# A change to a kernel

A Trainium2 kernel in Tile. Each change is traced through the code before it is run; then its result is given, and at the end why.

## The inputs

From the reference program:

~~~python
kernel_name = 'mk_adj_resnorm_d4_adj_512_239d31'
~~~

The reference program's inputs, by name, type and shape:

~~~text
x: float32 [3327, 512]
adj: int32 [3327, 3327]
L0_gnn_W: float32 [8, 512, 64]
L0_gnn_a1: float32 [8, 64]
L0_gnn_a2: float32 [8, 64]
L1_gnn_W_self: float32 [512, 512]
L1_gnn_b_self: float32 [512]
L1_gnn_W_nb: float32 [512, 512]
L1_gnn_b_nb: float32 [512]
L1_gnn_W_comb: float32 [1024, 512]
L1_gnn_b_comb: float32 [512]
L2_gnn_W_nb: float32 [512, 512]
L2_gnn_b_nb: float32 [512]
L2_gnn_W_line: float32 [512, 512]
L2_gnn_b_line: float32 [512]
L3_gnn_W: float32 [4, 128, 128]
L3_gnn_a: float32 [4, 256]
~~~

## The kernel

This version passes the check below. Parts that the changes do not touch are left out, as marked.

~~~python
from contextlib import ExitStack
import concourse.bass as bass
import concourse.tile as tile
from concourse import mybir
from concourse.masks import make_identity
from concourse._compat import with_exitstack
F32 = mybir.dt.float32
BF16 = mybir.dt.bfloat16
FP8 = mybir.dt.float8e4
F32R = mybir.dt.float32r
I32 = mybir.dt.int32
I8 = mybir.dt.int8
# ... lines 13 to 19 left out
DRAM = bass.MemoryType.DRAM
P = 128
# ... lines 22 to 48 left out
):
    nc = tc.nc
    N, D = x.shape
    NB = (N + P - 1) // P
    NP = NB * P
    LAST = N - (NB - 1) * P
    DC = D // P
    def row(src, n, rows=P):
        return bass.AP(tensor=src.tensor, offset=src.offset, ap=[[0, rows], [1, n]])
    const = ctx.enter_context(tc.tile_pool(name="const", bufs=1))
    dram = ctx.enter_context(tc.tile_pool(name="dram", bufs=1, space=DRAM))
# ... lines 60 to 120 left out
        for c0 in range(0, n, P):
# ... lines 122 to 127 left out
    def gat(lname, src, dst, H, OUT, load_weights, first):
        FUSED = OUT < P
        M = OUT + 1 if FUSED else OUT
        HM = H * M
        with ExitStack() as lay:
# ... lines 133 to 144 left out
            with tc.tile_pool(name=lname + "pw", bufs=1) as wp, \
                    tc.tile_pool(name=lname + "px", bufs=3) as xp, \
                    tc.tile_pool(name=lname + "pp", bufs=2, space=PSUM) as ps:
# ... lines 148 to 154 left out
                for b in range(NB):
# ... lines 156 to 160 left out
                    xt = xp.tile([P, DC, P], F32, name="xt")
# ... lines 162 to 166 left out
                    for c in range(DC):
                        nc.tensor.matmul(pf, xt[:, c, :], wa[:, c, :], start=c == 0, stop=c == DC - 1)
                    nc.vector.tensor_copy(f[:, :, b], pf)
                    if first:
                        wb = xp.tile([P, H, M], F32, name="wb")
                        nc.vector.tensor_copy(wb[:, :, :OUT], pw)
                        if FUSED:
                            nc.gpsimd.memset(wb[:, :, OUT:M], 1.0)
# ... lines 175 to 179 left out
            with ExitStack() as pa:
                one = pa.enter_context(tc.tile_pool(name=lname + "a1", bufs=1))
                two = pa.enter_context(tc.tile_pool(name=lname + "a2", bufs=2))
                ps = pa.enter_context(tc.tile_pool(name=lname + "ap", bufs=4, space=PSUM))
# ... lines 184 to 186 left out
                for b in range(NB):
                    ab = two.tile([P, NP], I32, name="ab")
                    load_adj(ab, b)
                    mneg = one.tile([P, NP], BF16, name="mneg", bufs=1 if first else 2)
                    if first:
# ... lines 192 to 202 left out
                        for q0 in range(0, NB, 8):
# ... lines 204 to 207 left out
                            nc.scalar.activation(ct[:, q0 * P:(q0 + n) * P],
                                                 pc[:, :n, :].rearrange("p q i -> p (q i)"),
                                                 AF.Identity, bias=minus1)
# ... lines 211 to 217 left out
            with tc.tile_pool(name=lname + "s", bufs=2) as sp, \
                    tc.tile_pool(name=lname + "sp", bufs=2, space=PSUM) as ps:
# ... lines 220 to 224 left out
                columns_to_rows(ps, sp, uv_d, uv.rearrange("p h s b -> p (h s b)"), H * 2 * NB)
                if first:
                    cols = sp.tile([P, 3, NB], F32, name="cols")
                    nc.vector.tensor_scalar(cols[:, 0, :], deg, 0.0, None, ALU.is_equal)
# ... lines 229 to 232 left out
                    columns_to_rows(ps, sp, rows_d, cols.rearrange("p s b -> p (s b)"), 3 * NB)
            with ExitStack() as pm:
                one = pm.enter_context(tc.tile_pool(name=lname + "m1", bufs=1))
                two = pm.enter_context(tc.tile_pool(name=lname + "m2", bufs=2))
                tp = pm.enter_context(tc.tile_pool(name=lname + "mt", bufs=4))
                fin = pm.enter_context(tc.tile_pool(name=lname + "mf", bufs=2))
# ... lines 239 to 244 left out
                with tc.tile_pool(name=lname + "cp", bufs=1, space=PSUM) as ps:
# ... lines 246 to 252 left out
                ps = pm.enter_context(tc.tile_pool(name=lname + "mp", bufs=2, space=PSUM))
                G = 512 // M
                for b0, nb in chunks(7):
                    W = nb * P
# ... lines 257 to 262 left out
                    for h in range(H):
# ... lines 264 to 268 left out
                        if not FUSED:
                            den = ps.tile([1, 2, 512], F32, name="den", bufs=1)
                        for j in range(NB):
                            t = tp.tile([P, 7 * P], F32, name="t")
                            tw = t[:, :W]
                            t3 = tw.rearrange("p (b i) -> p b i", i=P)
                            nc.scalar.activation(tw, ur[:, 1, :W], AF.Identity, bias=af2[:, h, j:j + 1])
                            nc.vector.scalar_tensor_tensor(tw, ur[:, 0, :W], f[:, H + h, j:j + 1], tw,
                                                           ALU.add, ALU.max)
                            nc.vector.scalar_tensor_tensor(t3, cc[:, :nb, j, :], BIG, t3, ALU.mult, ALU.min)
                            nc.scalar.activation(tw, tw, AF.Exp)
                            for s in range(2):
                                nc.tensor.matmul(acc[:M, s, :hw], wh[:, j, h * M:(h + 1) * M],
# ... lines 282 to 286 left out
                        for s in range(2):
                            nc.tensor.matmul(acc[:M, s, :hw], colsum[:, h * M:(h + 1) * M],
                                             empty[:, s * hw:(s + 1) * hw], start=False, stop=True)
                        ot = two.tile([P, 7 * P], F32, name="ot")
                        nc.scalar.copy(ot[:M, :W].rearrange("p (s i) -> p s i", s=2), acc[:M, :, :hw])
                        rden = two.tile([P, 7, 1], F32, name="rden")
                        if not FUSED:
# ... lines 294 to 297 left out
                            nc.scalar.copy(dr[:, :W].rearrange("p (s i) -> p s i", s=2), den[:, :, :hw])
# ... lines 299 to 302 left out
                        for q0 in range(0, nb, G):
                            n = min(G, nb - q0)
                            pt = ps.tile([P, G, M], F32, name="pt", tag="tr")
                            for q in range(n):
                                nc.tensor.transpose(pt[:, q, :], ot[:M, (q0 + q) * P:(q0 + q + 1) * P],
                                                    ident[:M, :M])
                            if FUSED:
                                nc.vector.reciprocal(rden[:, q0:q0 + n], pt[:, :n, OUT:M])
                            nc.vector.tensor_mul(hb[:, q0:q0 + n, h, :], pt[:, :n, :OUT],
                                                 rden[:, q0:q0 + n].to_broadcast([P, n, OUT]))
                    for q in range(nb):
# ... lines 314 to 322 left out
                        layernorm_store(fin, e, b0 + q, dst)
    def aggregate(lname, src, dst, edge, rrow, load_weights, dense):
        with ExitStack() as lay:
            one = lay.enter_context(tc.tile_pool(name=lname + "1", bufs=1))
            two = lay.enter_context(tc.tile_pool(name=lname + "2", bufs=2))
            three = lay.enter_context(tc.tile_pool(name=lname + "3", bufs=3))
            fin = lay.enter_context(tc.tile_pool(name=lname + "f", bufs=2))
            pa = lay.enter_context(tc.tile_pool(name=lname + "pa", bufs=1, space=PSUM))
            ps = lay.enter_context(tc.tile_pool(name=lname + "ps", bufs=2, space=PSUM))
# ... lines 332 to 335 left out
            for b0, nb in chunks(4):
                W = nb * P
# ... lines 338 to 349 left out
                at = two.tile([P, DC, 4 * P], F32, name="at")
                for c in range(DC):
                    nc.vector.tensor_mul(at[:, c, :W], acc[:, c, :W], rr[:, :W])
                xt = two.tile([P, DC, 4 * P], F32, name="xt")
                for c in range(DC):
# ... lines 355 to 357 left out
                    nc.scalar.copy(xt[:, c, :W], pt[:, :W])
                dense(one, fin, ps, weights, b0, nb, at, xt, xr, dst)
    def transposed_weight(one, two, ps, src, name):
        wt = one.tile([P, DC, D], F32, name=name)
        raw = two.tile([P, DC, D], F32, name="raw", bufs=1)
        nc.sync.dma_start(raw, src.rearrange("(c p) d -> p c d", p=P))
        for c in range(DC):
# ... lines 365 to 367 left out
            nc.scalar.copy(wt[:, c, :], pt)
        return wt
    def l0_weights(wp, xp):
        H, _, OUT = l0_w.shape
# ... lines 372 to 375 left out
        for s, src in enumerate((l0_a1, l0_a2)):
# ... lines 377 to 381 left out
    def l1_weights(one, two, ps):
        ws = one.tile([P, DC, D], F32, name="ws")
        nc.sync.dma_start(ws, l1_w_self.rearrange("(c p) o -> p c o", p=P))
        wn = one.tile([P, DC, D], F32, name="wn")
        nc.sync.dma_start(wn, l1_w_nb.rearrange("(c p) o -> p c o", p=P))
# ... lines 387 to 394 left out
        return ws, wn, wc, bc, bs
    def l1_dense(one, fin, ps, weights, b0, nb, at, xt, xr, dst):
        ws, wn, wc, bc, bs = weights
        W = nb * P
        comb = one.tile([P, 2 * DC, 4 * P], F32, name="comb")
        for s, (w, v) in enumerate(((ws, xt), (wn, at))):
            for o in range(DC):
# ... lines 402 to 405 left out
                nc.scalar.activation(comb[:, s * DC + o, :W], pt[:, :W], AF.Identity, bias=bs[:, s, o:o + 1])
        for q in range(nb):
# ... lines 408 to 414 left out
            layernorm_store(fin, y, b0 + q, dst)
# ... lines 416 to 418 left out
    def l2_weights(one, two, ps):
        wn = transposed_weight(one, two, ps, l2_w_nb, "wn")
# ... lines 421 to 425 left out
        return wn, wl, bn, bl
    def l2_dense(one, fin, ps, weights, b0, nb, at, xt, xr, dst):
        wn, wl, bn, bl = weights
        for q in range(nb):
            z = []
            for name, w, bias, v in (("xj", wn, bn, at), ("xi", wl, bl, xt)):
# ... lines 432 to 438 left out
                z.append(zz)
# ... lines 440 to 442 left out
            layernorm_store(fin, y, b0 + q, dst)
    aggregate("l2", xs_d[1], xs_d[2], l2_edge, 2, l2_weights, l2_dense)
    def l3_weights(wp, xp):
        H, K, OUT = l3_w.shape
# ... lines 447 to 457 left out
        for c in range(4):
            for s in range(4):
                part, at = table[c][s]
                nc.vector.tensor_copy(w[:, c, :, s * Q:(s + 1) * Q], part[:, :, at, :])
# ... lines 462 to 472 left out
GROUP = 4
SPAN = 10
LATE = 10
DENSE0 = 12
DENSE = 2
AHEAD = 2
# ... lines 479 to 485 stand in the diff
        self.cuts, self.room, self.K, self.rounds, self.at = cuts, room, K, rounds, at
        L = self.L = -(-room // P)
        self.idx = pool.tile([P, L], U32, name=f"idx{name}")
        self.dst = pool.tile([P, L], BF16, name=f"dst{name}")
        self.nmid = pool.tile([P, 1], F32, name=f"nmid{name}")
    def places(self, c):
        return min(P, self.room - c * P)
class Banks:
    def __init__(self, rest, **pools):
        self.rest, self.pools, self.shared = rest, pools, {}
    def tile(self, *args, **kw):
        tag = kw.pop("tag", kw["name"])
        tag = self.shared.get(tag, tag)
        return self.pools.get(tag, self.rest).tile(*args, tag=tag, **kw)
class Ring:
    def __init__(self, width, *tiles):
        self.parts = [t[:, :t.shape[1] // width * width].rearrange("p (n w) -> p n w", w=width) for t in tiles]
        self.part, self.at, self.live = 0, 0, []
    def ahead(self):
        return self.parts[self.part].shape[1] - self.at
    def take(self, g):
        if self.at + g > self.parts[self.part].shape[1]:
            self.part, self.at = (self.part + 1) % len(self.parts), 0
        part, at = self.part, self.at
        self.at += g
        assert all(part != q or at + g <= a or a + n <= at for q, a, n in self.live)
        self.live.append((part, at, g))
        return self.parts[part][:, at:at + g, :]
    def done(self):
        self.live.pop(0)
class Stages:
    def __init__(self):
        self.live = []
    def add(self, stages):
        self.live.append(stages)
    def step(self):
        for stages in list(self.live):
            if next(stages, self) is self:
# ... lines 524 to 529 left out
def sparse_path(ctx, tc, flag_i, x, adj, l0_w, l0_a1, l0_a2, l1_w_self, l1_b_self, l1_w_nb, l1_b_nb,
                l1_w_comb, l1_b_comb, l2_w_nb, l2_b_nb, l2_w_line, l2_b_line, l3_w, l3_a, out):
    nc = tc.nc
    N, D = x.shape
    NB = (N + P - 1) // P
    NP = NB * P
    LAST = N - (NB - 1) * P
    DC = D // P
    HW = NP // 2
    assert LAST == P - 1 and NB % 2 == 0
    def row(src, n, rows=P):
        return bass.AP(tensor=src.tensor, offset=src.offset, ap=[[0, rows], [1, n]])
    def pool_in(lay, name, bufs=1, **kw):
        return lay.enter_context(tc.tile_pool(name=name, bufs=bufs, reuse_waits="tile", **kw))
    const = pool_in(ctx, "s_const")
    dram = ctx.enter_context(tc.tile_pool(name="s_dram", bufs=1, space=DRAM))
    keep = pool_in(ctx, "s_keep")
    order = [*range(1, FIRST + 1), 0, *range(FIRST + 1, NB)]
    lists = []
    for b in range(NB):
        parts = HEAVY if b == 0 else ((0, SEGMENTS[b], CAPS[b], SLOTS[b], SEGMENTS[b], 1),)
        total = parts[-1][1]
        lists.append([])
        for q, (s0, s1, room, K, n, rounds) in enumerate(parts):
            cuts = [int(NP * ((s0 + (s1 - s0) * s / n) / total) ** 2) // 2 * 2 for s in range(n + 1)]
            cuts = [c for i, c in enumerate(cuts) if i in (0, n) or c >= 8 * rounds]
            lists[b].append(EdgeList(keep, f"{b}_{q}", cuts, room, K, rounds, sum(map(len, lists)) - 0))
    NL = sum(map(len, lists))
# ... lines 558 to 581 left out
    lane1 = iota("lane1", P, BF16, 1, 1, 0)
# ... lines 583 to 590 left out
    before = const.tile([P, P], BF16, name="before")
# ... lines 592 to 601 left out
        nc.gpsimd.memset(dl[:, 0, 0:1], 0.5)
        nc.gpsimd.memset(dl[0:1, 0, 0:1], 0.5 + P / 2)
        nc.gpsimd.memset(dl[:, 1, 0:1], 0.0)
    point5 = const.tile([P, 1], F32, name="point5")
    nc.gpsimd.memset(point5, 0.5)
    H0, _, OUT0 = l0_w.shape
# ... lines 608 to 616 stand in the diff
    def store(dst_d, b, t, shift=0):
        for p0, p1 in rows_of(b):
            nc.sync.dma_start(dst_d[shift + b * P + p0:shift + b * P + p1, :], t[p0:p1])
    def load(t, src_d, b):
        if b == NB - 1:
            nc.gpsimd.memset(t[96:P, :], 0.0)
        for p0, p1 in rows_of(b):
            nc.sync.dma_start(t[p0:p1], src_d[b * P + p0:b * P + p1, :])
    def transposed(pool, ps, src, xsum=None, b=0):
# ... lines 626 to 628 left out
        xt = pool.tile([P, DC, P], F32, name="xt")
        if xsum is None:
            nc.scalar.copy(xt, pt)
            return xt
        n = LAST if b == NB - 1 else P
        for c in range(DC):
            nc.scalar.activation(xt[:, c, :n], pt[:, c, :n], AF.Identity, accum_out=xsum[:, c, b:b + 1])
        if n < P:
            nc.scalar.copy(xt[:, :, n:], pt[:, :, n:])
        return xt
    def times(ps, xt, w):
        po = ps.tile([P, D], F32, name="po")
        for c in range(DC):
            nc.tensor.matmul(po, xt[:, c, :], w[:, c], start=c == 0, stop=c == DC - 1)
        return po
# ... lines 644 to 649 left out
    def rstd(fin, mv):
        for _ in range(AHEAD):
# ... lines 652 to 675 left out
    def pieces(t3, t, src=None):
        src = t if src is None else src
        nc.scalar.copy(t3[:, 0], src)
        yield
        nc.vector.tensor_sub(t, src, t3[:, 0])
        yield
        nc.scalar.copy(t3[:, 1], t)
        yield
        nc.vector.tensor_sub(t3[:, 2], t, t3[:, 1])
    def scaled(o, y, mv, rs):
        nc.vector.tensor_scalar(o, y, mv[:, 0:1], rs, ALU.subtract, ALU.mult)
    def scaled_by_act(o, y, fin, mv, rs):
        nm = fin.tile([P, 1], F32, name="nm")
        nc.vector.scalar_tensor_tensor(nm, mv[:, 0:1], -1.0, rs, ALU.mult, ALU.mult)
        nc.scalar.activation(o, y, AF.Identity, bias=nm, scale=rs)
    def structure(big, mid, ps, m0):
# ... lines 692 to 703 left out
        def masks(b, ab):
            ms = []
            for s in range(2):
                m = m0[:, s * HW:(s + 1) * HW] if b == 0 else big.tile([P, HW], BF16, name="m", bufs=2)
                nc.scalar.activation(m, ab[s], AF.Sign, accum_out=half[:, s, b:b + 1])
                ms.append(m)
# ... lines 710 to 712 left out
        for k, b in enumerate(order):
# ... lines 714 to 718 left out
            if many:
                nc.vector.tensor_add(deg[:, b:b + 1], half[:, 0, b:b + 1], half[:, 1, b:b + 1])
                lone = mid.tile([P, 1], F32, name="lone")
                nc.vector.tensor_scalar(lone, deg[:, b:b + 1], 0.0, None, ALU.is_equal)
            for q, l in enumerate(lists[b]):
# ... lines 724 to 730 left out
                for s in range(len(cuts) - 1):
# ... lines 732 to 737 left out
                    if s == (len(cuts) - 1) // 2:
                        if q == 0 and ab is not None:
# ... lines 740 to 753 left out
                elif q == 0:
# ... lines 755 to 764 left out
                nc.scalar.activation(here, p1[:, 0:1], AF.Identity, bias=point5, scale=-1.0)
                nc.scalar.copy(start, p1[:, 0:1])
                nc.scalar.copy(sl[:, 0:1], p1[:, 0:1])
                nc.scalar.activation(l.nmid, p1[:, 1:2], AF.Identity, bias=ones[:, 0:1])
# ... lines 769 to 772 left out
                nc.scalar.copy(dl[:, 0, 1:1 + K + 1], p2[:, :K + 1])
                nc.vector.tensor_sub(dl[:, 1, 1:1 + K + 1], p2[:, :K + 1], dl[:, 0, 1:1 + K + 1])
                W = K + 2
                G = min(SPAN, 512 // W)
                for c0 in range(0, L, G):
                    g = min(G, L - c0)
                    u = mid.tile([P, g * P], BF16, name="u")
                    nc.scalar.activation(u, place[:, c0 * P:(c0 + g) * P], AF.Sign, bias=here)
# ... lines 781 to 787 left out
                    nc.scalar.copy(vc[:, :g * W], pv[:, :g * W])
# ... lines 789 to 791 left out
                    nc.vector.tensor_sub(off[:, :, 0], pos[:, c0:c0 + g], v[:, :, 1])
                    eq = mid.tile([P, g, K], I16, name="eq")
                    nc.vector.tensor_tensor(eq, slot[:, None, :K].to_broadcast([P, g, K]),
                                            off.to_broadcast([P, g, K]), ALU.is_equal)
                    nc.vector.tensor_mul(eq, eq, v[:, :, 2:])
                    with nc.allow_low_precision(reason="whole numbers below 4096"):
                        nc.vector.tensor_reduce(l.idx[:, c0:c0 + g], eq, AX.X, ALU.add)
                    nc.vector.scalar_tensor_tensor(l.dst[:, c0:c0 + g], l.idx[:, c0:c0 + g], 0.0, v[:, :, 0],
                                                   ALU.is_gt, ALU.mult)
            yield k
    def groups(ring, blocks=range(NB)):
        for b in blocks:
            at = 0
            for l in lists[b]:
                c0 = 0
                while c0 < l.L:
                    left = l.L - c0
                    g = -(-left // -(-left // GROUP))
                    if 1 < ring.ahead() < g:
                        g = ring.ahead()
                    yield b, l, c0, g, at
                    c0 += g
                    at += g
    def gather(ring, table, l, c0, g):
        t = ring.take(g)
        for c in range(g):
            m = l.places(c0 + c)
            nc.gpsimd.indirect_dma_start(
                out=t[:m, c, :], out_offset=None, in_=table[:, :],
                in_offset=bass.IndirectOffsetOnAxis(ap=l.idx[:m, c0 + c:c0 + c + 1], axis=0))
        return t
    def kept(sall, b, at, g):
        return None if sall is None or b == 0 else sall[:, first[b] + at:first[b] + at + g, :]
    def select(pool, which, c0, g, dtype=F32, s=None):
        kw = {} if s is None else dict(saturate=False)
        s = pool.tile([P, GROUP, P], dtype, name="sel") if s is None else s
        nc.vector.tensor_tensor(s[:, :g, :], lane1[:, None, :].to_broadcast([P, g, P]),
                                which[:, c0:c0 + g, None].to_broadcast([P, g, P]), ALU.is_equal, **kw)
        return s
    class Gat:
        def __init__(self, name, table, H, OUT, w, k):
            self.table, self.H, self.OUT, self.w, self.k = table, H, OUT, w, k
            self.M = OUT + 2
# ... lines 835 to 838 left out
        def products(self, ps, xt):
            pw = []
            for s in range(2):
                pw.append(ps.tile([P, self.w.shape[3]], F32, name="po"))
                for c in range(DC):
                    nc.tensor.matmul(pw[s], xt[:, c, :], self.w[:, c, s, :], start=c == 0, stop=c == DC - 1)
            return pw
        def write(self, b, pool, pw):
            H, OUT = self.H, self.OUT
            hh = H // 2
            tb = pool.tile([P, H, self.M], F32, name="tg")
            for s in range(2):
                by_head = pw[s].rearrange("p (h m) -> p h m", h=hh)
                nc.scalar.copy(tb[:, s * hh:(s + 1) * hh, :], by_head[:, :, 1:])
                nc.scalar.copy(self.fall[:, :2 * H, b].rearrange("p (k t h) -> p k t h", k=2, t=2)[:, :, s, :],
                               by_head[:, :, 0:OUT + 2:OUT + 1].rearrange("p h k -> p k h"))
            store(self.table, b, tb.rearrange("p h m -> p (h m)"), 2)
        def finish(self, pool, ps):
            H, OUT = self.H, self.OUT
            mean = pool.tile([1, H, self.M], F32, name="mean")
# ... lines 859 to 889 left out
            if self.k:
                wide = self.factors(pool, bc, f2)
            sh = pool.tile([P, H, NB], F32, name="sh")
            nc.vector.tensor_tensor(sh, f1, bc[:, :H, None].to_broadcast([P, H, NB]), ALU.add)
# ... lines 894 to 898 left out
            for _ in pieces(self.own, self.fall[:, H:, :]):
                pass
            sp = pool.tile([P, H], F32, name="sp")
            nc.vector.tensor_add(sp, bc[:, :H], bc[:, H:2 * H])
            mxs = mx[:, 0:1]
            nc.vector.tensor_reduce(mxs, sp, AX.X, ALU.max)
            if self.k:
                nc.vector.tensor_tensor(mxs, mxs, wide, ALU.max)
            nc.vector.tensor_scalar(spread[:, self.k:self.k + 1], mxs, RANGE, None, ALU.is_gt)
        def factors(self, pool, bc, f2):
# ... lines 909 to 917 left out
            nc.vector.tensor_scalar(self.up, f2, most[:, 0:1], None, ALU.subtract)
            nc.vector.tensor_scalar(self.low, f2, GAT_ALPHA, most[:, 0:1], ALU.mult, ALU.subtract)
            for t in (self.up, self.low):
                nc.scalar.activation(t, t, AF.Exp)
            wide = pool.tile([P, 1], F32, name="wide")
# ... lines 923 to 929 stand in the diff
            for h in range(H):
                nc.vector.tensor_scalar(dg[:, h, :], ident, self.fall[:, h, 0:1], None, ALU.mult)
            pf = ps.tile([P, H * P], F32, name="pf", tag="pg")
            nc.tensor.matmul(pf, ones, dg.rearrange("p h i -> p (h i)"), start=True, stop=True)
            f1 = pool.tile([P, H, P], F32, name="f1b", bufs=1)
            nc.scalar.activation(f1, pf.rearrange("p (h i) -> p h i", i=P), AF.Exp, scale=1.0 - GAT_ALPHA)
            pl = ps.tile([P, H * P], F32, name="pl", tag="pg")
# ... lines 937 to 943 stand in the diff
            for s in range(2):
                nc.tensor.matmul(acc[s], lone, G[0:1, s * hh:(s + 1) * hh, :], start=True, stop=False)
# ... lines 946 to 952 stand in the diff
                    masks[0] = mp.tile([P, 4, P], F32, name="mk")
                    n = min(4, NB - c)
                    nc.scalar.activation(masks[0][:, :n, :], row0[:, c:c + n, :], AF.Identity)
                mask = masks[0]
                wt = pool.tile([P, H, P], F32, name="wt")
                for h in range(H):
                    nc.vector.tensor_scalar(wt[:m, h, :], f1[:m, h, :], self.up[:m, h, c:c + 1],
                                            self.low[:m, h, c:c + 1], ALU.mult, ALU.max)
                nc.vector.tensor_mul(wt[:m], wt[:m], mask[:m, c % 4, None, :].to_broadcast([m, H, P]))
                nc.scalar.copy(G[:m, :, OUT], ones[:m, :H])
                yield
                for h in range(H):
                    nc.tensor.matmul(acc[h // hh][:, h % hh, :OUT + 1], wt[:m, h, :], G[:m, h, :OUT + 1],
                                     start=False, stop=h % hh == hh - 1 and c == NB - 1)
                if c == NB - 1:
                    done(0, acc)
            for c in range(NB):
                yield unit(c)
        def group(self, item, pools, accs, done, sall=None):
            b, l, c0, g, at = item
            ring, sp, pacc, pone = pools
            H, OUT, M = self.H, self.OUT, self.M
            hh = H // 2
            G = gather(ring, self.table, l, c0, g)
            m = l.places(c0 + g - 1)
            for p0 in range(m, P, 32):
                nc.scalar.copy(G[p0:p0 + 32, g - 1].rearrange("p (h m) -> p h m", m=M)[:, :, OUT:],
                               zeros[p0:p0 + 32, :2 * H].rearrange("p (h s) -> p h s", s=2))
            far = sp.tile([P, GROUP * P], I16, name="far")
            nc.scalar.activation(far[:, :g * P], place[:, c0 * P:(c0 + g) * P], AF.Abs, bias=l.nmid, scale=2.0)
            yield
            have = kept(sall, b, at, g)
            ds = sp.tile([P, GROUP * P], BF16, name="ds")
# ... lines 986 to 988 left out
            pe = pg[:, :GROUP * 2 * H].rearrange("p (c s h) -> p c s h", c=GROUP, s=2)
            w = pg[:, GROUP * 2 * H:GROUP * 3 * H].rearrange("p (c h) -> p c h", c=GROUP)
# ... lines 991 to 994 left out
            S = sp.tile([P, GROUP, P], F32, name="sel")
            if have is None:
# ... lines 997 to 1000 left out
            sc = sp.tile([P, GROUP, 2, H], F32, name="sc")
            Gh = G.rearrange("p c (h m) -> p c h m", m=M)
# ... lines 1003 to 1006 left out
            if have is None:
                nc.scalar.copy(S[:, :g], turned[:, :g * P].rearrange("p (c i) -> p c i", i=P))
            else:
                nc.scalar.activation(S[:, :g], have, AF.Identity)
            yield
            Gc = G.rearrange("p c (h m) -> p (c h) m", m=M)
            nc.vector.tensor_mul(Gc[:, :, :OUT], Gc[:, :, :OUT],
                                 w[:, :g].rearrange("p c (h o) -> p (c h) o", o=1).to_broadcast([P, g * H, OUT]))
            yield
            if at == 0:
                accs[b] = [pacc.tile([P, hh, M], F32, name="acc") for s in range(2)]
            for c in range(g):
                m = l.places(c0 + c)
                for s in range(2):
                    nc.tensor.matmul(accs[b][s], S[:m, c, :], G[:m, c, s * hh * M:(s + 1) * hh * M],
                                     start=at + c == 0, stop=at + c == chunks_of[b] - 1)
            ring.done()
            if at + g == chunks_of[b]:
                done(b, accs.pop(b))
        def summed(self, fin, acc, xb):
            H, OUT = self.H, self.OUT
# ... lines 1028 to 1033 left out
            for s in range(2):
                for k in range(hh):
                    nc.scalar.activation(h[:, s, k], acc[s][:, k, :OUT], AF.Identity, scale=rden[:, s, k])
# ... lines 1037 to 1043 left out
            rs = yield from (rstd if self.k == 0 else power)(fin, mv)
# ... lines 1045 to 1053 left out
                score = w[:, c].rearrange("p s (h m) -> p s h m", h=hh)
                nc.vector.tensor_reduce(score[:, :, :, k * (OUT + 1)], pr, AX.X, ALU.add)
            nc.vector.tensor_scalar(score[:, :, :, OUT + 2], score[:, :, :, OUT + 1], GAT_ALPHA, None, ALU.mult)
    wpool = pool_in(ctx, "s_w")
    bias1 = wpool.tile([P, D], F32, name="bias1")
    row0 = wpool.tile([P, NB, P], FP8, name="row0")
# ... lines 1060 to 1066 stand in the diff
        at, free = free, free + n * mybir.dt.size(dtype) // 4
        return rows[:, at:free].bitcast(dtype)
    free = 0
    code = iota("code", NP, U16, 1, 2, 0, big)
    mid = pool_in(listlay, "l0mid")
    wx = pool_in(wxlay, "l1wx", side="right").tile([P, DC, D], F32, name="wx")
    wn = pool_in(lay, "l1wn", side="right").tile([P, DC, D], F32, name="wn1")
    work = Stages()
    with ExitStack() as pro:
        wp = pool_in(pro, "l0pw", side="right")
        xp = pool_in(pro, "l0px", 2, side="right")
        ps3 = pool_in(pro, "l0pp3", 3, space=PSUM)
        ps2 = pool_in(pro, "l0pp2", 2, space=PSUM)
        ps1 = pool_in(pro, "l0pp1", 1, space=PSUM)
        ps = Banks(ps1, po=ps3, tr=ps2)
        banks = Banks(ps1, pv=ps2)
        m0 = lent(NP, BF16)
        made = structure(big, mid, banks, m0)
        w0 = lent(DC * (D + 3 * H0)).rearrange("p (c s o) -> p c s o", c=DC, s=2)
# ... lines 1086 to 1089 left out
        a0 = lent(2 * D).rearrange("p (s h o) -> p s h o", s=2, h=H0)
        for s, src in enumerate((l0_a1, l0_a2)):
# ... lines 1092 to 1095 left out
        def projection(b):
            load(xres[b], x, b)
            yield
            xt = transposed(xp, ps, xres[b], g0.xsum, b)
            yield
            pw = g0.products(ps, xt)
            yield
            g0.write(b, xp, pw)
        def fused_weights():
            wc = lent(2 * DC * D).rearrange("p (c o) -> p c o", o=D)
# ... lines 1106 to 1112 left out
            for s, (src, o) in enumerate(((l1_w_self, wx), (l1_w_nb, wn))):
                for i in range(DC):
# ... lines 1115 to 1119 left out
                    po = times(ps, rt, wc[:, s * DC:(s + 1) * DC, :])
                    nc.scalar.copy(o[:, i, :], po)
            pb = ps.tile([P, D], F32, name="po")
            for k in range(2 * DC):
                bb = wp.tile([P, P], F32, name="bb", bufs=2)
                nc.vector.tensor_copy(bb, bs[:, k].to_broadcast([P, P]))
# ... lines 1126 to 1134 stand in the diff
            so_far = lent(NP, I16)
            nc.gpsimd.memset(rows[:, free:], 0.0)
            near = so_far.bitcast(BF16)
            nc.vector.tensor_tensor_scan(so_far, m0, m0, 0.0, ALU.add, ALU.bypass)
            for o in (row0, near0):
                if o is near0:
                    nc.vector.scalar_tensor_tensor(near, so_far, KEEP, m0, ALU.is_le, ALU.mult)
                for c0 in range(0, NB, 8):
                    g = min(8, NB - c0)
                    yield
                    pt = banks.tile([P, 8, P], BF16, name="lp")
                    for c in range(g):
                        src = m0 if o is row0 else near
                        nc.tensor.transpose(pt[:, c, :], src[:, (c0 + c) * P:(c0 + c + 1) * P], ident16)
                    nc.scalar.activation(o[:, c0:c0 + g, :], pt[:, :g, :], AF.Identity, saturate=False)
        ready, whole = -1, True
        def more(n=1):
            nonlocal ready, whole
            for k in range(n):
                b = next(made, None)
                whole = b is not None or ready == NB - 1
                ready = ready if b is None else b
# ... lines 1157 to 1171 left out
    pools = (Ring(H0 * (OUT0 + 2), rows), pool_in(lay, "l0s", 2, side="right"),
             pool_in(lay, "l0pa", 4, space=PSUM), pool_in(lay, "l0p2", 2, space=PSUM))
    fin = pool_in(lay, "l0f", side="right")
    ps = pool_in(lay, "l0p1", 1, space=PSUM)
    banks.rest, banks.pools, banks.shared = ps, {}, dict(lp="tr", pv="po")
    accs, xin = {}, {}
    def layer0(b, acc):
        work.add(layer0_end(b, acc))
    def layer0_end(b, acc):
        yield
        x1 = xres[b]
        e, mv, rs = yield from g0.summed(fin, acc, x1)
        scaled_by_act(x1, e, fin, mv, rs)
# ... lines 1185 to 1194 stand in the diff
        zb = fin.tile([P, D], F32, name="tb", bufs=2)
        nc.scalar.copy(zb, times(ps, xt, wx))
        store(z1_d, b, zb)
    wn2 = None
    def transposed_weights():
        for src, o in ((l2_w_nb, wn2), (l2_w_line, wl2)):
            for k in range(DC):
# ... lines 1202 to 1208 left out
                nc.scalar.copy(o[:, :, k * P:(k + 1) * P], pt)
    w2lay = ExitStack()
    for k, item in enumerate(groups(pools[0], order)):
        while ready < order.index(item[0]):
            more()
        work.add(g0.group(item, pools, accs, layer0))
        work.step()
# ... lines 1216 to 1223 stand in the diff
            rawp = pool_in(lay, "l2raw", 2)
            work.add(transposed_weights())
    work.drain()
    lay.close()
    ctx.enter_context(tc.manual_schedule())
# ... lines 1229 to 1233 left out
    def first_items():
        for c0 in range(0, NB, GROUP):
            yield 0, None, c0, min(GROUP, NB - c0), c0
    def mixed():
        left, ahead = list(range(1, NB)), 0
        mean = sum(chunks_of[1:]) / len(left)
        while left:
            b = left.pop(0 if ahead >= 0 else -1)
            ahead += mean - chunks_of[b]
            yield b
    def mean_group(item, table, whole0, done, sall=None):
        b, l, c0, g, at = item
        n = NB if b == 0 else chunks_of[b]
        if b == 0:
            G = ring.take(g)
            for c in range(g):
# ... lines 1250 to 1269 stand in the diff
    ends = Stages()
# ... lines 1271 to 1277 stand in the diff
    with ExitStack() as lay:
        fin = pool_in(lay, "l1f", 2)
        wp = pool_in(lay, "l2b")
        bn = wp.tile([P, D], F32, name="bn")
        nc.sync.dma_start(bn, row(l2_b_nb, D))
        bl = wp.tile([P, D], F32, name="bl")
        nc.sync.dma_start(bl, row(l2_b_line, D))
        ps = pool_in(lay, "l1ps", 2, space=PSUM)
        xts = pool_in(lay, "l1xt", 4)
        early, late, stored = list(range(NB - LATE0, NB)), [], set()
        def self_part(b):
            yield
            xt = transposed(xts, ps, xres[b])
            yield
            zb = fin.tile([P, D], F32, name="tb")
            nc.scalar.copy(zb, times(ps, xt, wx))
            store(z1_d, b, zb)
        def layer1_end(b, acc):
            yield
            zb = xin.pop(b)
# ... lines 1298 to 1302 left out
            rs = yield from root(fin, mv)
            x2 = xres[b]
            scaled(x2, y, mv, rs)
            yield
            xt = transposed(xts, ps, x2)
            yield
            po = times(ps, xt, wn2)
# ... lines 1310 to 1322 stand in the diff
            if xt is None:
                xt = transposed(xts, ps, xres[b])
                yield
            po = times(ps, xt, wl2)
            yield
            xi = fin.tile([P, D], F32, name="xi")
# ... lines 1329 to 1331 left out
        for items in (first_items(), groups(ring, range(1, NB))):
            for item in items:
                b, at = item[0], item[4]
                if at == 0:
                    assert b not in early
                    xin[b] = fin.tile([P, D], F32, name="zb", bufs=3)
                    load(xin[b], z1_d, b)
                work.add(mean_group(item, t1_d, row0, lambda b, acc: ends.add(layer1_end(b, acc))))
                if early:
                    ends.add(self_part(early.pop(0)))
                both()
        items = list(first_items())
        while items or late or work.live or ends.live:
            if items and all(k in stored for k in range(items[0][2], items[0][2] + items[0][3])):
                work.add(mean_group(items.pop(0), t2_d, near0, lambda b, acc: summed2.append((b, acc))))
            if late and len(items) < 7:
                ends.add(own_part(late.pop(0)))
# ... lines 1349 to 1351 left out
    sall = pool_in(ctx, "s_all").tile([P, first[NB], P], FP8, name="sall")
    with ExitStack() as lay:
        fin = pool_in(lay, "l2f", 2)
        ps4 = pool_in(lay, "l2p4", 4, space=PSUM)
        ps = Banks(pool_in(lay, "l2p2", 2, space=PSUM), po=ps4)
        wp = pool_in(lay, "l3w")
        w3 = wp.tile([P, DC, 2, (D + 3 * H3) // 2], F32, name="w3")
        g3 = Gat("g3", t3_d, H3, OUT3, w3, 1)
        def score_parts():
            Q = OUT3 // 4
            raw3 = wp.tile([P, H3, 4, Q], F32, name="raw3")
            nc.sync.dma_start(raw3.rearrange("p h s q -> p h (s q)"), l3_w.rearrange("h p o -> p h o"))
            a3 = wp.tile([P, 2, H3, OUT3], F32, name="a3")
            for s in range(2):
                nc.sync.dma_start(a3[:, s], bass.AP(tensor=l3_a.tensor, offset=l3_a.offset + s * OUT3,
                                                    ap=[[0, P], [2 * OUT3, H3], [1, OUT3]]))
            yield
            yield
            for c, parts in enumerate(((0, 1, 2, 3), (-1, 0, 3, -2), (-2, -3, 0, 1), (-3, 2, -1, 0))):
                yield
                for s, part in enumerate(parts):
                    o = by_heads(w3, c, H3)[:, :, :, s * Q:(s + 1) * Q]
                    src = raw3[:, :, abs(part), :].rearrange("p (s h) q -> p s h q", s=2)
                    if part < 0:
# ... lines 1376 to 1379 left out
            score_weights(w3, wp, a3, H3, OUT3)
        weights = score_parts()
        ends.add(weights)
        def layer2_end(b, acc):
# ... lines 1384 to 1390 left out
            rs = yield from root(fin, mv)
            scaled(xres[b], y, mv, rs)
            yield
            xt = transposed(fin, ps, xres[b], g3.xsum, b)
            yield
            pw = g3.products(ps, xt)
            yield
            g3.write(b, fin, pw)
        for item in groups(ring, mixed()):
            work.add(mean_group(item, t2_d, near0, lambda b, acc: ends.add(layer2_end(b, acc)), sall))
            both()
            if summed2 and weights not in ends.live:
                ends.add(layer2_end(*summed2.pop()))
# ... lines 1404 to 1413 stand in the diff
            ends.add(layer3_end(b, acc))
        def layer3_end(b, acc):
            yield
            e, mv, rs = yield from g3.summed(fin, acc, xres[b])
            o = fin.tile([P, D], F32, name="o")
            scaled_by_act(o, e, fin, mv, rs)
            store(out, b, o)
        def verdict():
# ... lines 1422 to 1430 left out
            room = fin.tile([P, NL], F32, name="room")
            for ls in lists:
                for l in ls:
                    nc.gpsimd.memset(room[:, l.at:l.at + 1], float(l.room))
            yield
            nc.vector.tensor_tensor(bad[:, 1, :], bad[:, 1, :], room, ALU.is_gt)
# ... lines 1437 to 1439 left out
            nc.vector.tensor_add(tot[:, 0:1], tot[:, 0:1], tot[:, 1:2])
            yield
            pt = pools[3].tile([P, 512], F32, name="pg")
            nc.tensor.matmul(pt[0:1, 0:1], tot[:, 0:1], ones[:, 0:1], start=True, stop=True)
            nc.vector.tensor_copy(flag_i, pt[0:1, 0:1])
        nc.scalar.preload_act_table_set("natural_log_exp_and_others")
# ... lines 1446 to 1452 stand in the diff
                unit = next(units, None)
                if unit is not None:
                    dense.add(unit)
                dense.step()
        ends.add(verdict())
        steps(DENSE0)
        for item in groups(pools[0], range(1, NB)):
            work.add(g3.group(item, pools, accs, layer3, sall))
# ... lines 1461 to 1465 left out
def kernel_body(ctx: ExitStack, tc: tile.TileContext, *args):
    nc = tc.nc
    pool = ctx.enter_context(tc.tile_pool(name="flagp", bufs=1))
# ... lines 1469 to 1477 left out
def kernel(**inputs):
# ... lines 1479 to 1481 left out
    from concourse import mybir as _mybir
    from concourse.bass_utils import run_bass_kernel_spmd as _run
    nc = _bacc.Bacc("TRN2", target_bir_lowering=False, num_devices=1)
    arrays, args = {}, []
    for name in _INS:
        a = _np.ascontiguousarray(inputs[name])
        arrays[f"in_{name}_dram"] = a
        args.append(nc.dram_tensor(f"in_{name}_dram", a.shape, _mybir.dt.from_np(a.dtype), kind="ExternalInput").ap())
    for i, (shape, dtype) in enumerate(_OUTS):
        dt = _mybir.dt.from_np(_np.dtype(dtype))
        args.append(nc.dram_tensor(f"out_{i}_dram", shape, dt, kind="ExternalOutput").ap())
# ... lines 1493 to 1497 left out
~~~

## The check

Each version is built for the chip and then run in the instruction-level simulator with its race detector on. The run must end, and the outputs must be finite and agree with the reference within bounds. A version can fail by a data race, a semaphore race, a deadlock, NaN or inf, wrong values, a read of memory that it has not written, or a refusal by the build. The simulator fills memory that was never written with NaN and refuses most reads of bytes that still belong to an earlier tile. Tile gives a tile its slot at its first write; tiles of one tag take their slots in the order in which the code first writes them, while other ready work may be reordered; a deadlock over slots is found when the kernel is built. The race detector takes semaphore waits and drains, with what follows from them, as order. Queue order serves between TensorE's matmuls and transposes, except in the row-tile case below; on another engine it does not order a compute instruction's write after an earlier compute instruction's read, whatever the distance. It also counts as data races, when nothing orders them, two engines on one PSUM bank and 32-partition quadrant, reads included; two matmuls from different row tiles of one tiling mode into one bank and quadrant; and two Pool instructions in which different Q7 cores both read or both write the same 16 partitions, the cores being counted from each operand's start partition. A wait on an engine's compute instruction covers its earlier compute instructions. Most reads of SBUF or PSUM bytes last written under another tensor's name are refused, padding included.

## Change 1, to the kernel above

~~~diff
--- before.py
+++ after.py
@@ -479,7 +479,7 @@
 LATE0 = 16
 FIRST = 3
 RING = 22 * 528
-MORE = 3072
+MEAN = 16
 RANGE = 60.0
 class EdgeList:
     def __init__(self, pool, name, cuts, room, K, rounds, at):
@@ -608,9 +608,9 @@
     H3, _, OUT3 = l3_w.shape
     ROWS = N + 2
     t0_d = dram.tile([ROWS, H0 * (OUT0 + 2)], F32, name="t0_d")
-    t1_d = dram.tile([ROWS, 3 * D], BF16, name="t1_d")
+    t1_d = dram.tile([ROWS, D], F32, name="t1_d")
     z1_d = dram.tile([NP, D], F32, name="z1_d")
-    t2_d = dram.tile([ROWS, 3 * D], BF16, name="t2_d")
+    t2_d = dram.tile([ROWS, D], F32, name="t2_d")
     t3_d = dram.tile([ROWS, H3 * (OUT3 + 2)], F32, name="t3_d")
     def rows_of(b):
         return [(0, P)] if b < NB - 1 else [(0, 112), (112, LAST)]
@@ -923,7 +923,7 @@
             nc.vector.scalar_tensor_tensor(wide, most[:, 2:3], GAT_ALPHA, most[:, 0:1], ALU.mult, ALU.add)
             nc.vector.scalar_tensor_tensor(wide, most[:, 3:4], 1.0 - GAT_ALPHA, wide, ALU.mult, ALU.add)
             return wide
-        def first_block(self, pool, ps, pacc, mp, none, done):
+        def first_block(self, pool, ps, pacc, mp, none, done, room):
             H, OUT, M = self.H, self.OUT, self.M
             hh = H // 2
             dg = pool.tile([P, H, P], F32, name="wt")
@@ -937,7 +937,9 @@
             nc.tensor.matmul(pl[0:1, :P], none, ident, start=True, stop=True)
             lone = pool.tile([P, H, P], F32, name="wt")[0:1, 0, :]
             nc.scalar.copy(lone, pl[0:1, :P])
-            G = pool.tile([P, H, M], F32, name="gd", bufs=4)
+            held = [t.rearrange("p (h m) -> p h m", m=M) for t in
+                    (room[:, q * H * M:(q + 1) * H * M] for q in range(GROUP))]
+            G = held[-1]
             nc.sync.dma_start(G[0:1].rearrange("p h m -> p (h m)"), self.table[0:1, :])
             nc.scalar.copy(G[0:1, :, OUT], ones[0:1, :H])
             acc = [pacc.tile([P, hh, M], F32, name="acc") for s in range(2)]
@@ -946,7 +948,7 @@
             masks = [None]
             def unit(c):
                 m = LAST if c == NB - 1 else P
-                G = pool.tile([P, H, M], F32, name="gd", bufs=4)
+                G = held[c % GROUP]
                 nc.sync.dma_start(G[:m].rearrange("p h m -> p (h m)"), self.table[2 + c * P:2 + c * P + m, :])
                 yield
                 if c % 4 == 0:
@@ -1060,7 +1062,8 @@
     near0 = wpool.tile([P, NB, P], FP8, name="near0")
     xres = [wpool.tile([P, D], F32, name=f"xres{b}") for b in range(NB)]
     lay, listlay, wxlay = ExitStack(), ExitStack(), ExitStack()
-    rows = pool_in(ctx, "s_rows").tile([P, RING], F32, name="gt")
+    room = pool_in(ctx, "s_rows")
+    rows = room.tile([P, RING], F32, name="gt", tag="ring")
     big = pool_in(listlay, "l0big")
     def lent(n, dtype=F32):
         nonlocal free
@@ -1126,9 +1129,9 @@
                 nc.tensor.matmul(pb, bb, wc[:, k, :], start=k == 0, stop=k == 2 * DC - 1)
             nc.vector.tensor_add(bias1, pb, bc)
         def first_rows():
-            zeros16 = lent(3 * D, BF16)
-            nc.gpsimd.memset(zeros16, 0.0)
-            zero = zeros16[0:1, :]
+            blank = lent(D)
+            nc.gpsimd.memset(blank, 0.0)
+            zero = blank[0:1, :]
             for r in range(2):
                 nc.sync.dma_start(t1_d[r:r + 1, :], zero)
                 nc.sync.dma_start(t2_d[r:r + 1, :], zero)
@@ -1185,10 +1188,8 @@
         xt = transposed(fin, ps, x1)
         yield
         tb = fin.tile([P, D], F32, name="tb", bufs=2)
-        t3 = fin.tile([P, 3, D], BF16, name="t3", bufs=2)
-        for _ in pieces(t3, tb, times(ps, xt, wn)):
-            pass
-        store(t1_d, b, t3.rearrange("p s d -> p (s d)"), 2)
+        nc.scalar.copy(tb, times(ps, xt, wn))
+        store(t1_d, b, tb, 2)
         if b >= NB - LATE0:
             return
         yield
@@ -1216,8 +1217,10 @@
         more(2 if k % 8 == 0 else 1)
         if ready == NB - 1 and wn2 is None:
             listlay.close()
-            extra = pool_in(ctx, "s_more").tile([P, MORE], F32, name="gx")
-            sp = pool_in(ctx, "s_sel", 3)
+            aside = pool_in(ctx, "s_more", 2)
+            for _ in range(2):
+                aside.tile([P, GROUP * H3 * (OUT3 + 2)], F32, name="gx", tag="aside")
+            sp = pool_in(ctx, "s_sel", 2)
             wp = pool_in(w2lay, "l2w")
             wn2 = wp.tile([P, DC, D], F32, name="wn2")
             wl2 = wp.tile([P, DC, D], F32, name="wl2")
@@ -1250,20 +1253,32 @@
                 m = LAST if c0 + c == NB - 1 else P
                 r0 = 2 + (c0 + c) * P
                 nc.gpsimd.dma_start(G[:m, c, :], table[r0:r0 + m, :])
-            S = whole0[:, c0:c0 + g, :]
-            yield
         else:
             G = gather(ring, table, l, c0, g)
-            yield
-            S = select(sp, l.dst, c0, g, BF16, kept(sall, b, at, g))
+        yield
+        S, hi = sels.pop(0), upper.pop(0)
+        sels.append(S)
+        upper.append(hi)
+        if b == 0:
+            nc.scalar.activation(S[:, :g], whole0[:, c0:c0 + g, :], AF.Identity)
+        elif sall is None:
+            nc.vector.tensor_tensor(S[:, :g], lane1[:, None, :].to_broadcast([P, g, P]),
+                                    l.dst[:, c0:c0 + g, None].to_broadcast([P, g, P]), ALU.is_equal)
+        else:
+            have = select(sp, l.dst, c0, g, BF16, kept(sall, b, at, g))
+            nc.scalar.activation(S[:, :g], have, AF.Identity)
+        nc.scalar.copy(hi[:, :g], G)
+        yield
+        lo = G.bitcast(F32R)
+        nc.vector.tensor_sub(lo, G, hi[:, :g].bitcast(F32))
         yield
         if at == 0:
             accs[b] = pacc.tile([P, D], F32, name="acc")
         for c in range(g):
-            m = LAST if b == 0 and c0 + c == NB - 1 else P if b == 0 or sall else l.places(c0 + c)
-            for k in range(3):
-                nc.tensor.matmul(accs[b], S[:m, c, :], G[:m, c, k * D:(k + 1) * D],
-                                 start=at + c + k == 0, stop=k == 2 and at + c == n - 1)
+            m = l.places(c0 + c) if b else LAST if c0 + c == NB - 1 else P
+            for k, part in enumerate((hi, lo)):
+                nc.tensor.matmul(accs[b], S[:m, c, :], part[:m, c, :],
+                                 start=at + c + k == 0, stop=k == 1 and at + c == n - 1)
         ring.done()
         if at + g == n:
             done(b, accs.pop(b))
@@ -1271,7 +1286,14 @@
     def both():
         work.step()
         ends.step()
-    ring = Ring(3 * D, rows.bitcast(BF16), extra.bitcast(BF16))
+    gm = room.tile([P, RING], F32R, name="gm", tag="ring")
+    wide, narrow = GROUP * D, GROUP * P
+    ring = Ring(D, gm[:, :MEAN * D].bitcast(F32))
+    upper = [gm[:, MEAN * D:MEAN * D + wide]]
+    upper += [aside.tile([P, GROUP * H3 * (OUT3 + 2)], F32R, name="hi", tag="aside")[:, :wide] for _ in range(2)]
+    upper = [t.rearrange("p (c d) -> p c d", d=D) for t in upper]
+    sels = [gm[:, MEAN * D + wide:MEAN * D + wide + narrow].rearrange("p (c i) -> p c i", i=P)]
+    sels += [sp.tile([P, GROUP, P], F32R, name="selr") for _ in range(2)]
     mlay = ExitStack()
     pacc = pool_in(mlay, "l1pa", 2, space=PSUM)
     summed2 = []
@@ -1310,13 +1332,11 @@
             yield
             tb = fin.tile([P, D], F32, name="tb")
             nc.vector.tensor_add(tb, po, bn)
-            t3 = fin.tile([P, 3, D], BF16, name="t3")
             if b < NB - LATE:
                 ends.add(own_part(b, xt))
             else:
                 late.append(b)
-            yield from pieces(t3, tb)
-            store(t2_d, b, t3.rearrange("p s d -> p (s d)"), 2)
+            store(t2_d, b, tb, 2)
             stored.add(b)
         def own_part(b, xt=None):
             yield
@@ -1404,10 +1424,14 @@
         while work.live or ends.live:
             both()
         assert not summed2
+        rows = room.tile([P, RING], F32, name="gr", tag="ring")
+        extra = [aside.tile([P, GROUP * H3 * (OUT3 + 2)], F32, name=name, tag="aside") for name in ("gx", "gd")]
+        for t in (rows, extra[0]):
+            nc.gpsimd.memset(t, 0.0)
         g3.finish(fin, ps)
     mlay.close()
     with ExitStack() as lay:
-        pools = (Ring(H3 * (OUT3 + 2), rows, extra), pool_in(lay, "l3s", 3),
+        pools = (Ring(H3 * (OUT3 + 2), rows, extra[0]), pool_in(lay, "l3s", 3),
                  pool_in(lay, "l3pa", 4, space=PSUM), pool_in(lay, "l3p1", 3, space=PSUM))
         fin = pool_in(lay, "l3f", 2)
         def layer3(b, acc):
@@ -1446,7 +1470,7 @@
         nl = fin.tile([P, 1], F32, name="nl")
         nc.vector.tensor_scalar(nl, deg[:, 0:1], 0.0, None, ALU.is_equal)
         units = g3.first_block(pool_in(lay, "l3d", 2), pools[3], pools[2], pool_in(lay, "l3pm", 1, space=PSUM),
-                               nl, layer3)
+                               nl, layer3, extra[1])
         dense = Stages()
         def steps(n):
             for _ in range(n):
~~~

### Trace

1. Inventory, in diff order.
 - `MORE` goes and `MEAN = 16` comes.
 - `t1_d` and `t2_d` become `[ROWS, D]` F32.
 - `first_block` takes `room`; its rotating `gd` tiles become four slices `held`.
 - Pool `s_rows` is kept as `room`; `rows` gets tag `ring` (bufs 1).
 - The zero rows come from `lent(D)`.
 - `layer0_end` stores `tb` directly; `t3` goes.
 - `s_more` becomes `aside`, bufs 2, with two `gx` tiles of tag `aside`; `s_sel` drops to 2 bufs.
 - `mean_group` forms F32R `S`, `hi` and `lo`, has one more `yield`, and issues two matmuls per chunk instead of three.
 - `gm`, `upper` and `sels` are new, and the ring covers 16 chunks.
 - `layer1_end` stores `tb` without `pieces`.
 - `rows` (`gr`) and `extra` (`gx`, `gd`) are made again after layer 2 and partly zeroed.

2. Sizes. `po` as one bank and the ring constant 22*528 fit D=512 and H0=8, OUT0=64. `pf` as `[P, H*P]` in one bank fits H3=4, OUT3=128, so a table row has 4*130 = 520 words. `gm` uses 8192 + 2048 + 512 = 10752 of 11616 words. `aside` tiles have 4*520 = 2080 words: `hi` needs 2048, and `held` needs exactly 4*520.

3. Space. Old `s_more` plus `s_sel` is 12288 + 3*1024 = 15360 bytes. New is 2*8320 + 2*2048 = 20736, since `select` is now called here with `sall` slices only and never makes a `sel` tile. Growth is 5376. Layers 0 and 1 each give back 2*3072 from `t3`, and layer 3 gives back 4*2080 from `gd`. Layer 2 gives nothing back, but has no `wn2` and `wl2`, if `w2lay` closes in unprinted lines. The total cannot be formed.

4. Zero rows. `blank` is 512 F32 words, its memset precedes the DMAs, and `zero` matches `t1_d[r:r + 1, :]`. The printed hunk is the whole use of the old name, so no dangling `zeros16` remains there.

5. Slots of tag `ring`. The order of first writes is `rows`, `gm`, `gr`. Layer 0 is closed by `work.drain()` before `gm` is made, and `gr` comes after `while work.live or ends.live`. Each predecessor's accessors are all earlier in code, so one slot suffices. For `aside`, the two early `gx` are never written and so take no slot; then `hi`, `hi`, `gx`, `gd` follow, and the last two wait for releases already behind them.

6. Does `nc.scalar.copy(hi[:, :g], G)` read unwritten bytes? It reads 128 partitions, while a gather writes only `[:m]`, and `gm` is never memset. By hand: `first_items()` comes first. `early` with `LATE0 = 16` and the assert that block 0 is not in it make NB at least 17. Groups 0 to 3 take chunks 0-3, 4-7, 8-11 and 12-15, each with `m = P`, because NB-1 is not below 16. So all 16 slots are fully written under the name `gm` in the first pass. Later partial gathers, and the 127-row chunk NB-1, leave stale finite `gm` values in their tail partitions. The matmul takes only `[:m]`. The first ring pass covers the read.

7. Ring overlap. An item now takes its chunks at step k, writes `S` and `hi` at k+1, `lo` at k+2, and multiplies and calls `ring.done()` at k+3. The live list runs oldest first, so at the take of item k+3 only k+1 and k+2 remain: 8 chunks, up to 3 skipped at the wrap, and 4 new ones make 15, within 16. The assert holds.

8. Rotation of `sels` and `upper`. Three of each. Item k pops at step k+1; the same pair returns for item k+3 at step k+4, after item k's matmuls in code. The tile dependency then orders the overwrite after PE's reads.

9. Operands. `S`, `hi` and `lo` are all written with dtype F32R by ScalarE or VectorE; gathers go through an F32 view, so no DMA casts. `tensor_sub` writes each element over its own input, both inputs starting at partition 0. The output is 512 fp32 columns in one bank, with start on chunk 0, k=0 and stop on the last chunk, k=1. Shortened lhsT partitions all start at 0. Selections are 0 and 1, and `hi + lo` recovers the value up to the rounding of `lo`. The Trainium skill does not say how many bits float32r keeps.

10. Does the added stage upset a slot count? `xin[b]` has `bufs=3`, loaded when `at == 0` and read in the second stage of `layer1_end`. With g groups in a block, that stage moves from step s+g+2 to s+g+3, while the load three blocks on is at s plus three blocks' groups. For the load to follow that read in code, two following blocks must together exceed 3 groups, where 2 sufficed to be exceeded before. Two groups per block satisfy this; a one-group block beside a two-group one would not. `CAPS` and lines 1298 to 1302 are left out, so this remains an exposure, not a finding.

11. `layer1_end` without `pieces`: the store is emitted before `stored.add(b)`, so the `t2_d` reads of block 0 still follow it in code. `own_part(b, xt)` is added at the same stage as before, leaving the `xts` count alone.

12. Layer 3. `gr` and `gx` are memset whole before any gather, covering the tail partitions that `tensor_mul` reads. The ring has 22 + 4 chunks; layer 0 ran the same `group` code on 22. `held[3]` takes the lone row, whose 520 words the DMA writes, then its matmul reads them; unit 3 rewrites it later. Unit c multiplies two steps after its load and unit c+4 loads four steps after, so overlap tracking on `gd` orders them. Every read of `held` is `[:m]` as loaded.

13. Names. `room` in `verdict` is a local of that function, and the earlier loop variable `room` is finished before the pool takes the name. `sp` and `aside` are bound in the `wn2 is None` branch, before use.

14. Weighing. No printed line gives a certain fault. The riskiest new access is the full-partition read of `G` in never-zeroed `gm`, closed by `first_items()` filling all 16 chunks. What remains is the `zb` slot margin, layer 2 space and the builder's view of F32R operands. The forecast is a pass.

Verdict before the run: it passes the check (chance of passing: 66 in 100).

### Result

The version passed the check. It also gave the right result on a Trainium2 chip.

## Why change 1 passed

A near version read memory that it had not written, or went out of bounds:

~~~text
RuntimeError: Attempt to read data for sbuf tensor gr_13521 (id: 1675) accessed memory that's potentially conflicting with
  - gm_8153 (line 1289, id: 1182)
~~~

From that version to this one:

~~~diff
--- before.py
+++ after.py
@@ -480,5 +480,5 @@
 FIRST = 3
 RING = 22 * 528
-MEAN = 17
+MEAN = 16
 RANGE = 60.0
 class EdgeList:
@@ -1425,9 +1425,11 @@
             both()
         assert not summed2
+        rows = room.tile([P, RING], F32, name="gr", tag="ring")
+        extra = [aside.tile([P, GROUP * H3 * (OUT3 + 2)], F32, name=name, tag="aside") for name in ("gx", "gd")]
+        for t in (rows, extra[0]):
+            nc.gpsimd.memset(t, 0.0)
         g3.finish(fin, ps)
     mlay.close()
     with ExitStack() as lay:
-        rows = room.tile([P, RING], F32, name="gr", tag="ring")
-        extra = [aside.tile([P, GROUP * H3 * (OUT3 + 2)], F32, name=name, tag="aside") for name in ("gx", "gd")]
         pools = (Ring(H3 * (OUT3 + 2), rows, extra[0]), pool_in(lay, "l3s", 3),
                  pool_in(lay, "l3pa", 4, space=PSUM), pool_in(lay, "l3p1", 3, space=PSUM))
~~~

The easiest break was layer 3's reuse of the ring's bytes under a new tile name. In `group`, `gather` writes only `t[:m, c, :]`. The printed copy from `zeros` clears only the `OUT:` columns of the tail partitions. `nc.vector.tensor_mul(Gc[:, :, :OUT], ...)` then reads all 128 partitions, so the tail's other columns are read without a layer 3 write.

The line that covers them is `nc.gpsimd.memset(t, 0.0)`, over `rows` (`gr`) and `extra[0]` (`gx`), before any gather. It also gives `gr` its slot, after `while work.live or ends.live` has drained the users of `gm`.

The near version made the same `gr` without that memset, and only after `mlay.close()`; its `MEAN = 17` changes how `gm` is divided, not what is written under the name `gr`. Its message says that a read of `gr` met bytes of `gm`, which shared tag `ring`. The reading instruction is not named; the `tensor_mul` is the likely one. The rule, from the check and the message, is that most reads of bytes last written under another tensor's name are refused.

In the kernel before the change, one tile `gt` served every layer, so a stale tail of the ring kept the same name. What the near version would do on the chip is not run.

The trace in hindsight. Step 12 decided it: it names the whole memset of `gr` and `gx` and the tail partitions that `tensor_mul` reads, which is the near version's failure. Step 14 ranks the `gm` read of step 6 as riskier; that read is also closed, since four groups of 4 fill all 16 chunks. Step 3 rested on the unprinted closing of `w2lay`, and step 10 on left-out `CAPS`. The pass settles that the space suffices and that the `zb` slots do not deadlock; the chip result settles that the F32R precision is sufficient for these inputs.

To carry over. When one long-lived tile is split into successive tiles of one tag, look for every full-partition read after a partial gather, and check that the new name has written those tail bytes first.
